# A change to a kernel

A Trainium2 kernel in raw Bass. Each change is traced through the code before it is run; then its result is given, and at the end why.

## The inputs

The reference program's inputs, by name, type and shape:

~~~text
x: float32 [32, 128, 128]
cond_512: float32 [32, 64]
L0_cond_k_aff_w: float32 [128, 64]
L0_cond_k_aff_b: float32 [128]
L0_cond_k_w: float32 [128, 128]
L0_cond_k_b: float32 [128]
L0_cond_o_aff_w: float32 [128, 64]
L0_cond_o_aff_b: float32 [128]
L0_cond_o_w: float32 [128, 128]
L0_cond_o_b: float32 [128]
L0_ffn_Wr: float32 [8, 128]
L0_ffn_br: float32 [8]
L0_ffn_W1: float32 [8, 512, 128]
L0_ffn_b1: float32 [8, 512]
L0_ffn_W2: float32 [8, 128, 512]
L0_ffn_b2: float32 [8, 128]
L0_ffn_ln_w: float32 [128]
L0_ffn_ln_b: float32 [128]
~~~

## The kernel

This version passes the check below. Parts that the changes do not touch are left out, as marked.

~~~python
import math
from contextlib import ExitStack
import concourse.bass as bass
from concourse import mybir
class Chain:
    def __init__(self, engine, sem):
        self.engine, self.sem, self.n = engine, sem, 0
    def __call__(self, ins):
        self.n += 1
        ins.then_inc(self.sem, 1)
        self.engine.wait_ge(self.sem, self.n)
def adaln_ffn(nc, x, xt, heads, small, w1s, w2t, norm, b2, out):
    f32, i32, u32, bf16 = mybir.dt.float32, mybir.dt.int32, mybir.dt.uint32, mybir.dt.bfloat16
    ALU, ACT, AX = mybir.AluOpType, mybir.ActivationFunctionType, mybir.AxisListType
    N, B, F = x.shape
    S = heads.shape[0]
    E, Q = w2t.shape[1], w2t.shape[2]
    FF = 128 * Q
    H = 16
    D = F // H
    J = 4
    C = B // J
    R = H // 2 + 1
    TOP = 2
    K = TOP * J * C + E - 1
    LISTS = C + 1
    CAP = C * J
    OFFSET = E * (E - 1) // 2
    W = F + 2
    NX, NB, NY = 24, 7, 8
    LEAD, AHEAD = 11, 67
    PLACES, START = 8, 2
    P = 3
    FILL = 12
    DEMOD_EPS, LN_EPS = 1e-8, 1e-12
    SCALE = 1.0 / math.sqrt(D)
    NOWHERE = 1.0
    FAR = 65536.0
    def known(r):
        return K if r == LISTS - 1 else TOP * J * (r + 1) - E + 1
    release = [min(r for r in range(LISTS) if n < known(r)) for n in range(K)]
    def home(n):
        r = release[n]
        return n - TOP * J * r + E - 1, r
    def chunk_of(r):
        return min(r, C - 1)
# ... lines 47 to 51 left out
    LAST = q
    TILES = E * CAP + E - 1
    xs = nc.dram_tensor("xs", (TILES * 128, W), f32, kind="Internal").ap()
    yd = nc.dram_tensor("yd", (C * 128 * J * TOP, F), f32, kind="Internal").ap()
    b2d = nc.dram_tensor("b2d", (E, P, F), bf16, kind="Internal").ap()
    with ExitStack() as ctx:
        def sb(name, shape, dt=f32):
            return ctx.enter_context(nc.sbuf_tensor(name, shape, dt))
        def pb(name):
            return ctx.enter_context(nc.psum_tensor(name, [128, 512], f32))
        def sem(name):
            return ctx.enter_context(nc.semaphore(name))
# ... lines 64 to 71 left out
        before = sb("before", [128, 128], bf16)
        ones_b = sb("ones_b", [128, 128], bf16)
# ... lines 74 to 84 left out
        pair = sb("pair", [128, 4 * J * H * H])
        kk = pair[:, 0:4 * J * F].rearrange("p (u j a f) -> p u j a f", u=2, j=J, a=2)
        prob = pair[:, 4 * J * F:8 * J * F].rearrange("p (u j h s) -> p u j h s", u=2, j=J, h=H)
        prod = sb("prod", [128, J, R, F])
        SF = sb("SF", [128, J, 2, H, H])
        mx, rs, rinv = sb("mx", [128, J, H]), sb("rs", [128, J, H]), sb("rinv", [128, J, H])
        av = sb("av", [128, J, H, F])
        lg, top = sb("lg", [128, J, E]), sb("top", [128, J, 8])
        topi = sb("topi", [128, J, 8], u32)
        gap, th = sb("gap", [128, 2, J, TOP]), sb("th", [128, 2, J, TOP])
        pick = sb("pick", [128, 2, TOP, J, E])
        picked = sb("picked", [128, 2, J, E], bf16)
        at2, at3 = sb("at2", [128, J, E]), sb("at3", [128, TOP, J, E])
        row_x = sb("row_x", [128, C, TOP, J], i32)
        region = sb("region", [128, E])
        base = sb("base", [128, C, E])
        ended = sb("ended", [128, E], i32)
        tiled = sb("tiled", [128, E], i32)
        full = sb("full", [128, LISTS + 1, E], i32)
        first = sb("first", [128, LISTS + 1, E])
        earlier = sb("earlier", [128, E, 2, E])
        counted = sb("counted", [128, E, 2 * E])
        tile_gap = sb("tile_gap", [128, 2, 1 + 2 * E])
        change = sb("change", [128, 2, 2 * E])
        chosen = sb("chosen", [128, 2, 2 * E])
        found = sb("found", [128, 2])
        slotno = sb("slotno", [128, LISTS, 2])
        slot_tab = sb("slot_tab", [128, LISTS, 2], i32)
        last_row = sb("last_row", [128, C, E], i32)
        last_tile = sb("last_tile", [128, C, E], i32)
        needed = sb("needed", [128, C])
        through = sb("through", [128, C], i32)
        W1B = FF + Q
        xg = sb("xg", [128, NX, W])
        yb = fill[:, :, :].rearrange("p r f -> p (r f)")[:, 0:NY * F].rearrange("p (n f) -> p n f", n=NY)
        b2_sb = sb("b2_sb", [E, F])
        b2s = sb("b2s", [E, P, F], bf16)
        b2r = [sb(f"b2r{n}", [E, F]) for n in range(2)]
        xgT = sb("xgT", [F, 2, 128])
        w1b = sb("w1b", [F, NB, W1B])
        h = sb("h", [128, 2, Q, 128])
        late = [pair[:, n:n + W1B] for n in range(0, 4 * J * H * H - W1B + 1, W1B)]
        flat = prod[:, :, :, :].rearrange("p j r f -> p (j r f)")
        late += [flat[:, n:n + W1B] for n in range(0, J * R * F - W1B + 1, W1B)]
        LATE = next(n for n in range(K) if chunk_of(release[n]) == C - 1)
        assert K - LATE <= NB + len(late)
        assert TOP * J * (C - 1) + E - 1 <= AHEAD < K - 1
        def up_weights(n):
            if LATE <= n < LATE + len(late):
                return late[n - LATE], None
            m = n if n < LATE else n - len(late)
            return w1b[:, m % NB], m - NB
        left = SF[:, :, :, :, :].rearrange("p j a h s -> p (j a h s)")
        holds = left[:, 0:C * LISTS * E].rearrange("p (c r e) -> p c r e", c=C, r=LISTS)
        shift = left[:, 1024:1024 + LISTS * E].rearrange("p (r e) -> p r e", e=E)
        slot_of = left[:, 1280:1280 + C * E].rearrange("p (c e) -> p c e", e=E)
        spare = kT[:, :, :].rearrange("p j n -> p (j n)")
        stats = spare[:, 0:6 * B].rearrange("p (b k) -> p b k", k=6)
        twice, var, y0, y1, nb = (spare[:, n * B:(n + 1) * B].unsqueeze(2) for n in range(7, 12))
        yg = av[:, :, :, :].rearrange("p j h f -> p (j h f)").rearrange("p (c j t f) -> p c j t f", c=C, j=J, t=TOP)
        res = yg[:, :, :, 1]
        pX, pO, pZ, pR, pG, pY = (pb(n) for n in ("pX", "pO", "pZ", "pR", "pG", "pY"))
        pH = [pb("pH0"), pb("pH1")]
        pOZ = [pO, pZ]
        pxg, py = pG[:, 0:128], pY[:, 0:F]
        plg = pR[:, 0:J * E].rearrange("p (j e) -> p j e", e=E)
        prank = pR[:, 32:32 + J * E].rearrange("p (j e) -> p j e", e=E)
        pcount = pR[:, 64:64 + E]
        def tiles(p):
            return p[:, :].rearrange("p (j n) -> p j n", j=J)
        summed = {C - 1: pX}
        def whole(c):
            return tiles(summed[c]) if c in summed else yg[:, c, :, 0]
        names = ["heads_in", "small_in", "norm_in", "b2_in", "b2_kept", "b2_placed", "w2_in", "filled", "fill_set", "one_set",
                 "const0", "const1", "squared", "b2_split", "style_ps", "style_ready", "dsum_ps", "std_ready",
                 "demod_ready", "xT_ready", "kT_ps", "kT_ready", "k_ps", "kk_ready", "s_ready", "dup_ready", "sf_ready",
                 "dif_ready", "prob_ready", "av_ready", "o_ps", "oT_ready", "z_ps", "zT_ready", "zt_ps", "z_ready",
                 "lg_ps", "gap_ready", "th_ready", "picked_ready", "rank_ps", "placed", "aimed", "weighed",
                 "slots_ready", "xg_ps", "xgT_ready", "h_ps", "h_ready", "y_ps", "y_ready",
                 "res_in", "x_shifted", "y_landed", "needs_ready", "dev_ready", "scaled", "sum_ps", "fin_ready", "out_done", "dve_chain"]
        s = {n: sem(n) for n in names}
        xT_in = [sem(f"xT_in{n}") for n in range(2)]
        scattered = [sem(f"scattered{c}") for c in range(C)]
        xg_in = [sem(f"xg_in{n}") for n in range(NX)]
        w1_in = [sem(f"w1_in{n}") for n in range(NX)]
        y_out = [sem(f"y_out{n}") for n in range(NY)]
        y_in = [sem(f"y_in{c}") for c in range(C)]
        FILLS = -(-TILES // FILL)
        with nc.Block() as block:
            @block.sync
            def _(sp):
                def load(dst, src, done):
                    sp.dma_start(dst, src).then_inc(done, 16)
# ... lines 178 to 194 left out
                def load_tokens(n):
                    p, r = home(n)
                    sp.wait_ge(s["slots_ready"], r + 1)
                    sp.wait_ge(scattered[chunk_of(r)], 16 * TOP * J)
                    if n >= NX:
                        sp.wait_ge(y_out[(n - NX) % NY], 16 * ((n - NX) // NY + 1))
                    tile = sp.value_load(slot_tab[p:p + 1, r, 1:2])
                    load(xg[:, n % NX], xs[bass.ds(tile * 128, 128), :], xg_in[n % NX])
                def load_weights(n):
                    p, r = home(n)
                    sp.wait_ge(s["slots_ready"], r + 1)
                    expert = sp.value_load(slot_tab[p:p + 1, r, 0:1])
                    weights, used = up_weights(n)
                    if used is None:
                        sp.wait_ge(s["s_ready"], C)
                        sp.wait_ge(s["av_ready"], C * J)
                    elif used >= 0:
                        sp.wait_ge(s["h_ready"], used + 1)
                    load(weights, w1s[bass.ds(expert * F, F), :], w1_in[n % NX])
                def results_in(c):
                    if c in until:
                        sp.wait_ge(s["y_landed"], until[c])
                    rows = yd[c * 128 * J * TOP:(c + 1) * 128 * J * TOP, :]
                    load(yg[:, c], rows.rearrange("(p j t) f -> p j t f", j=J, t=TOP), y_in[c])
                def store(c):
                    sp.wait_ge(s["fin_ready"], c + 1)
                    load(out[:, c * J:c * J + J], res[:, c], s["out_done"])
                until = {}
                def slots_needed():
                    sp.wait_ge(s["o_ps"], J * (C + 1))
                    sp.wait_ge(s["needs_ready"], 1)
                    for c0, c in ((0, C // 2 - 1), (C // 2, C - 2), (C - 1, C - 1)):
                        until[c0] = sp.value_load(through[0:1, c:c + 1], min_val=1, max_val=K)
# ... lines 228 to 247 left out
                for u in range(NY):
                    sp.wait_ge(y_out[u], 16 * len(range(u, K, NY)))
                sp.wait_ge(s["out_done"], 16 * C)
            @block.gpsimd
            def _(pool):
                GP = nc.gpsimd
# ... lines 254 to 285 left out
                def scatter(c, t, j):
                    if (t, j) == (0, 0):
                        pool.wait_ge(s["z_ready"], c + 1)
                        pool.wait_ge(s["weighed"], c + 1)
                        pool.wait_ge(s["aimed"], c + 1)
                        if c == 0:
                            pool.wait_ge(s["filled"], 16 * FILLS)
                    index = bass.IndirectOffsetOnAxis(ap=row_x[:, c, t, j:j + 1], axis=0)
                    GP.indirect_dma_start(xs, index, zrow[:, c * J + j, t, :], None).then_inc(scattered[c], 16)
                def results_out(n):
                    pool.wait_ge(s["y_ready"], n + 1)
                    index = bass.IndirectOffsetOnAxis(ap=xg[:, n % NX, F:F + 1].bitcast(i32), axis=0)
                    GP.indirect_dma_start(yd, index, yb[:, n % NY, :], None, bounds_check=C * 128 * J * TOP - 1,
                                          oob_is_err=False).then_inc(y_out[n % NY], 16)
                    if n == LATE:
                        for m in range(LATE - NY, LATE):
                            pool.wait_ge(y_out[m % NY], 16 * (m // NY + 1))
                        pool.sem_inc(s["y_landed"], LATE)
                    elif n > LATE + 1:
                        confirm(n - 2)
                def confirm(n):
                    pool.wait_ge(y_out[n % NY], 16 * (n // NY + 1))
                    pool.sem_inc(s["y_landed"], 1)
                def places(c, a, b):
                    for q in range(c * PLACES + a, c * PLACES + b):
                        if q - 1 in slot_at:
                            results_out(slot_at[q - 1])
# ... lines 313 to 327 left out
            def _(act):
                A = nc.scalar
                act.dma_start(x_in[:, 0], xt[:, 0:J]).then_inc(xT_in[0], 16)
                act.wait_ge(s["one_set"], 1)
                A.activation(one[:, :], one[:, :], ACT.Sqrt)
                def per_batch(c, dst, src, scales, which, bias, done):
                    for j in range(J):
                        b = c * J + j
                        last = A.activation(dst[:, j], src[:, j], ACT.Identity, scale=scales[:, which, b:b + 1],
                                            bias=bias)
                    last.then_inc(done, 1)
                def style_tokens(c):
                    act.wait_ge(xT_in[c % 2], 16 * (c // 2 + 1))
                    if c:
                        act.wait_ge(s["kT_ps"], c)
                    per_batch(c, xT, x_in[:, c % 2], style, 0, 0.0, s["xT_ready"])
                def load_tokens(c):
                    act.wait_ge(s["xT_ready"], c - 1)
                    act.dma_start(x_in[:, c % 2], xt[:, c * J:c * J + J]).then_inc(xT_in[c % 2], 16)
                def demod_keys(c):
                    act.wait_ge(s["kT_ps"], c + 1)
                    per_batch(c, kT, tiles(pX), demod, 0, cols[:, 1:2], s["kT_ready"])
                def keys(c):
                    act.wait_ge(s["k_ps"], c + 1)
                    if c >= 2:
                        act.wait_ge(s["av_ready"], (c - 1) * J)
                    A.copy(kk[:, c % 2], tiles(pX).unsqueeze(2).broadcast_to([128, J, 2, F])
                           ).then_inc(s["kk_ready"], 1)
                def mirror(c):
                    act.wait_ge(s["s_ready"], c + 1)
                    A.copy(SF[:, :, 1, :, 1:H - R + 1], SF[:, :, 0, :, 1:H - R + 1]).then_inc(s["dup_ready"], 1)
                    act.wait_ge(s["dup_ready"], c + 1)
                    whole = SF[:, :, :, :, :]
                    turned = bass.AP(tensor=whole.tensor, offset=whole.offset + R * H + H - R,
                                     ap=[list(whole.ap[0]), [2 * H * H, J], [H, H], [H - 1, H - R]])
                    A.copy(SF[:, :, 0, :, R:H], turned).then_inc(s["sf_ready"], 1)
                def exponent(c):
                    act.wait_ge(s["dif_ready"], c + 1)
                    A.activation(prob[:, c % 2], SF[:, :, 0], ACT.Exp, scale=SCALE).then_inc(s["prob_ready"], 1)
                def style_output(c, j):
                    act.wait_ge(s["o_ps"], J * c + J + j + 1)
                    b = c * J + j
                    A.activation(oT[:, j], tiles(pOZ[j % 2])[:, j], ACT.Identity, scale=style[:, 1, b:b + 1]
                                 ).then_inc(s["oT_ready"], 1)
                def demod_output(c):
                    act.wait_ge(s["z_ps"], c + 1)
                    per_batch(c, zT, tiles(pZ), demod, 1, cols[:, 3:4], s["zT_ready"])
                def outputs(c):
                    act.wait_ge(s["zt_ps"], c + 1)
                    A.copy(zrow[:, c * J:c * J + J, :, 0:F], tiles(pZ).unsqueeze(2).broadcast_to([128, J, TOP, F])
                           ).then_inc(s["z_ready"], 1)
                def route(c):
                    act.wait_ge(s["gap_ready"], c + 1)
                    A.activation(th[:, c % 2], gap[:, c % 2], ACT.Tanh, scale=0.5).then_inc(s["th_ready"], 1)
                def tokens_in(n):
                    act.wait_ge(s["xg_ps"], n + 1)
                    if n >= 2:
                        act.wait_ge(s["h_ps"], n - 1)
                    A.copy(xgT[:, n % 2], pxg).then_inc(s["xgT_ready"], 1)
                def hidden(n):
                    act.wait_ge(s["h_ps"], n + 1)
                    if n >= 2:
                        act.wait_ge(s["y_ps"], n - 1)
                    weights, _ = up_weights(n)
                    for q in range(Q):
                        last = A.activation(h[:, n % 2, q], pH[n % 2][:, 128 * q:128 * q + 128], ACT.Gelu,
                                            bias=weights[:, FF + q:FF + q + 1])
                    last.then_inc(s["h_ready"], 1)
                def results(n):
                    act.wait_ge(s["y_ps"], n + 1)
                    if n >= NY:
                        act.wait_ge(y_out[n % NY], 16 * (n // NY))
                    A.activation(yb[:, n % NY], py, ACT.Copy, scale=xg[:, n % NX, F + 1:F + 2]
                                 ).then_inc(s["y_ready"], 1)
                def places(c, a, b):
                    for q in range(c * PLACES + a, c * PLACES + b):
                        if q + 1 in slot_at:
                            tokens_in(slot_at[q + 1])
                        if q in slot_at:
                            hidden(slot_at[q])
                        if q - 1 in slot_at:
                            results(slot_at[q - 1])
                act.wait_ge(s["style_ready"], 1)
                style_tokens(0)
                act.wait_ge(s["style_ready"], 2)
                A.activation(dtmp[:, :, :], dsum[:, :, :], ACT.Sqrt).then_inc(s["std_ready"], 1)
                act.wait_ge(s["demod_ready"], 1)
                demod_keys(0)
                style_tokens(1)
                keys(0)
                load_tokens(2)
                act.wait_ge(s["const1"], 1)
                for c in range(C + 1):
                    if c:
                        style_output(c - 1, J - 1)
                    places(c, 0, 1)
                    if c:
                        demod_output(c - 1)
                    if c + 3 < C:
                        load_tokens(c + 3)
                    places(c, 1, 2)
                    if c:
                        outputs(c - 1)
                    if c < C:
                        mirror(c)
                    places(c, 2, 3)
                    if c:
                        route(c - 1)
                    places(c, 3, 4)
                    if c < C:
                        exponent(c)
                    places(c, 4, 6)
                    if c + 1 < C:
                        demod_keys(c + 1)
                    places(c, 6, 7)
                    if c + 1 < C:
                        keys(c + 1)
# ... lines 445 to 453 left out
                def scale_results(c):
                    act.wait_ge(s["dev_ready"], 1 + c // (C // 2))
                    for j in range(J):
                        b = c * J + j
                        last = A.activation(res[:, c, j], whole(c)[:, j], ACT.Identity, scale=y1[:, b], bias=nb[:, b])
                    last.then_inc(s["scaled"], 1)
# ... lines 460 to 462 left out
            def _(dve):
                V = nc.vector
                link = Chain(dve, s["dve_chain"])
                V.memset(one[:, :], 1.0).then_inc(s["one_set"], 1)
                dve.wait_ge(s["small_in"], 16)
                V.tensor_tensor(out=sq[:, 0], in0=kwT, in1=kwT, op=ALU.mult)
                V.tensor_tensor(out=sq[:, 1], in0=owT, in1=owT, op=ALU.mult).then_inc(s["squared"], 1)
                dve.wait_ge(s["style_ps"], 1)
                V.tensor_tensor(out=style[:, 0], in0=pO[:, 0:B], in1=cols[:, 0:1].broadcast_to([F, B]), op=ALU.add)
                link(V.tensor_tensor(out=style[:, 1], in0=pO[:, B:2 * B], in1=cols[:, 2:3].broadcast_to([F, B]),
                                     op=ALU.add))
                V.tensor_tensor(out=style2[:, :, :], in0=style[:, :, :], in1=style[:, :, :], op=ALU.mult
                                ).then_inc(s["style_ready"], 1)
                dve.wait_ge(s["dsum_ps"], 1)
                V.tensor_scalar(out=dsum[:, :, :], in0=pZ[:, 0:2 * B].rearrange("p (a b) -> p a b", a=2),
                                scalar1=DEMOD_EPS, scalar2=None, op0=ALU.add).then_inc(s["style_ready"], 1)
                dve.wait_ge(s["std_ready"], 1)
                def rsqrt(out_, v, sd, t):
                    link(V.reciprocal(sd, sd))
                    link(V.tensor_tensor(out=t, in0=sd, in1=v, op=ALU.mult))
                    link(V.tensor_tensor(out=t, in0=t, in1=sd, op=ALU.mult))
                    link(V.tensor_scalar(out=t, in0=t, scalar1=-0.5, scalar2=1.5, op0=ALU.mult, op1=ALU.add))
                    return V.tensor_tensor(out=out_, in0=t, in1=sd, op=ALU.mult)
                rsqrt(demod[:, :, :], dsum[:, :, :], dtmp[:, :, :], style2[:, :, :]).then_inc(s["demod_ready"], 1)
                def window(half, j0, nj, dist):
                    whole = kk[:, :, :, :, :]
                    return bass.AP(tensor=whole.tensor, offset=kk[:, half, j0].offset,
                                   ap=[list(whole.ap[0]), [2 * F, nj], [D, dist], [1, F]])
                def scores(c):
                    dve.wait_ge(s["kk_ready"], c + 1)
                    link(V.tensor_tensor(out=prod[:, :, :, :], in0=tiles(pX).unsqueeze(2).broadcast_to([128, J, R, F]),
                                         in1=window(c % 2, 0, J, R), op=ALU.mult))
                    V.tensor_reduce(out=SF[:, :, 0, :, 0:R].rearrange("p j h s -> p j s h"),
                                    in_=prod[:, :, :, :].rearrange("p j r (h d) -> p j r h d", d=D), axis=AX.X,
                                    op=ALU.add).then_inc(s["s_ready"], 1)
                def split_biases():
                    dve.wait_ge(s["b2_in"], 16)
                    link(V.tensor_copy(b2s[:, 0], b2_sb[:, :]))
                    link(V.tensor_tensor(out=b2r[0][:, :], in0=b2_sb[:, :], in1=b2s[:, 0], op=ALU.subtract))
                    link(V.tensor_copy(b2s[:, 1], b2r[0][:, :]))
                    link(V.tensor_tensor(out=b2r[1][:, :], in0=b2r[0][:, :], in1=b2s[:, 1], op=ALU.subtract))
                    V.tensor_copy(b2s[:, 2], b2r[1][:, :]).then_inc(s["b2_split"], 1)
                def less_max(c):
                    dve.wait_ge(s["sf_ready"], c + 1)
                    link(V.tensor_reduce(out=mx[:, :, :], in_=SF[:, :, 0], axis=AX.X, op=ALU.max))
                    V.tensor_tensor(out=SF[:, :, 0], in0=SF[:, :, 0],
                                    in1=mx[:, :, :].unsqueeze(3).broadcast_to([128, J, H, H]), op=ALU.subtract
                                    ).then_inc(s["dif_ready"], 1)
                def normalise(c):
                    dve.wait_ge(s["prob_ready"], c + 1)
                    p = prob[:, c % 2]
                    link(V.tensor_reduce(out=rs[:, :, :], in_=p, axis=AX.X, op=ALU.add))
                    link(V.reciprocal(rinv[:, :, :], rs[:, :, :]))
                    link(V.tensor_tensor(out=p, in0=p, in1=rinv[:, :, :].unsqueeze(3).broadcast_to([128, J, H, H]),
                                         op=ALU.mult))
                def attend(c, j):
                    dve.wait_ge(s["o_ps"], J * c + j + 1)
                    p = prob[:, c % 2, j].rearrange("p h s -> p s h").unsqueeze(3).broadcast_to([128, H, H, D])
                    v = window(c % 2, j, 1, H)
                    v = bass.AP(tensor=v.tensor, offset=v.offset, ap=[list(v.ap[0]), [D, H], [D, H], [1, D]])
                    V.tensor_tensor(out=av[:, j].rearrange("p s (h d) -> p s h d", d=D), in0=p, in1=v, op=ALU.mult
                                    ).then_inc(s["av_ready"], 1)
                def choose(c):
                    u = c % 2
                    dve.wait_ge(s["lg_ps"], c + 1)
                    if c == 0:
                        dve.wait_ge(s["norm_in"], 16)
                        dve.wait_ge(s["const1"], 1)
                    link(V.tensor_tensor(out=lg[:, :, :], in0=plg, in1=br_row.unsqueeze(1).broadcast_to([128, J, E]),
                                         op=ALU.add))
# ... lines 533 to 542 left out
                    link(V.tensor_tensor(out=pick[:, u],
                                         in0=topi[:, :, 0:TOP].rearrange("p j t -> p t j").unsqueeze(3).broadcast_to(bc),
                                         in1=iota_e[:, :].unsqueeze(1).unsqueeze(1).broadcast_to(bc), op=ALU.is_equal))
                    V.tensor_tensor(out=picked[:, u], in0=pick[:, u, 0], in1=pick[:, u, 1], op=ALU.add
                                    ).then_inc(s["picked_ready"], 1)
                def weigh(c):
                    dve.wait_ge(s["th_ready"], c + 1)
                    V.tensor_scalar(out=zrow[:, c * J:c * J + J, :, F + 1], in0=th[:, c % 2], scalar1=0.5, scalar2=0.5,
                                    op0=ALU.mult, op1=ALU.add).then_inc(s["weighed"], 1)
                def place(c):
                    u = c % 2
                    taken = base[:, c - 1] if c else region[:, :]
                    dve.wait_ge(s["rank_ps"], c + 1)
                    V.tensor_tensor(out=base[:, c], in0=pcount, in1=taken, op=ALU.add)
                    V.tensor_tensor(out=at2[:, :, :], in0=prank, in1=taken.unsqueeze(1).broadcast_to([128, J, E]),
                                    op=ALU.add).then_inc(s["placed"], 1)
                    dve.wait_ge(s["placed"], c + 1)
                    link(V.tensor_tensor(out=at3[:, :, :, :],
                                         in0=at2[:, :, :].unsqueeze(1).broadcast_to([128, TOP, J, E]), in1=pick[:, u],
                                         op=ALU.mult))
                    with nc.allow_low_precision(reason="whole numbers"):
                        V.tensor_reduce(out=row_x[:, c], in_=at3[:, :, :, :], axis=AX.X, op=ALU.add
                                        ).then_inc(s["aimed"], 1)
                def complete(c):
                    link(V.tensor_scalar(out=ended[:, :], in0=base[:, c], scalar1=0.0, scalar2=None, op0=ALU.add))
                    link(V.tensor_scalar(out=full[:, c + 1], in0=ended[:, :], scalar1=7, scalar2=None,
                                         op0=ALU.logical_shift_right))
                def complete_last():
                    link(V.tensor_scalar(out=ended[:, :], in0=base[:, C - 1], scalar1=127.0, scalar2=None,
                                         op0=ALU.add))
                    link(V.tensor_scalar(out=full[:, LISTS], in0=ended[:, :], scalar1=7, scalar2=None,
                                         op0=ALU.logical_shift_right))
                    link(V.tensor_scalar(out=tiled[:, :], in0=full[:, C - 1], scalar1=1.0, scalar2=None, op0=ALU.add))
                    link(V.tensor_tensor(out=full[:, C], in0=tiled[:, :], in1=full[:, LISTS], op=ALU.min))
                def list_slots(n):
                    u = n % 2
                    both = full[:, n:n + 2].rearrange("p a e -> p (a e)")
                    link(V.tensor_tensor(out=counted[:, :, :],
                                         in0=both.unsqueeze(1).broadcast_to([128, E, 2 * E]),
                                         in1=earlier[:, :, :, :].rearrange("p k a e -> p k (a e)"), op=ALU.mult))
                    link(V.tensor_reduce(out=first[:, n + 1], in_=counted[:, :, :], axis=AX.X, op=ALU.add))
                    V.tensor_tensor(out=tile_gap[:, 1 - u, 1:1 + E], in0=full[:, n], in1=first[:, n + 1],
                                    op=ALU.subtract)
                    link(V.tensor_tensor(out=tile_gap[:, u, 1 + E:1 + 2 * E], in0=full[:, n], in1=first[:, n + 1],
                                         op=ALU.subtract))
                    link(V.tensor_tensor(out=change[:, 1], in0=tile_gap[:, u, 1:1 + 2 * E],
                                         in1=tile_gap[:, u, 0:2 * E], op=ALU.subtract))
                    since = first[:, n:n + 2].rearrange("p a e -> p (a e)").unsqueeze(1).broadcast_to([128, 2, 2 * E])
                    link(V.scalar_tensor_tensor(out=chosen[:, :, :], in0=since, scalar=slotno[:, n, 1:2],
                                                in1=change[:, :, :], op0=ALU.is_le, op1=ALU.mult))
# ... lines 593 to 616 left out
                def shift_residual(c):
                    if c == 0:
                        dve.wait_ge(s["res_in"], 16)
                    V.tensor_tensor(out=xall[:, c * J:c * J + J], in0=xall[:, c * J:c * J + J],
                                    in1=lnb.unsqueeze(1).broadcast_to([128, J, F]), op=ALU.add
                                    ).then_inc(s["x_shifted"], 1)
                def total(c):
                    b = c * J
                    if c in summed:
                        dve.wait_ge(s["sum_ps"], 1 + list(summed).index(c))
                    else:
                        dve.wait_ge(y_in[c], 16)
                        dve.wait_ge(s["z_ready"], c + 1)
                        link(V.tensor_tensor(out=yg[:, c, :, 0], in0=yg[:, c, :, 0], in1=yg[:, c, :, 1], op=ALU.add))
                        link(V.tensor_tensor(out=yg[:, c, :, 0], in0=yg[:, c, :, 0], in1=zrow[:, b:b + J, 0, 0:F],
# ... lines 632 to 651 left out
                def finish(c):
                    dve.wait_ge(s["scaled"], c + 1)
                    link(V.tensor_tensor(out=res[:, c], in0=res[:, c], in1=lnw.unsqueeze(1).broadcast_to([128, J, F]),
                                         op=ALU.mult))
                    dve.wait_ge(s["x_shifted"], c + 1)
                    V.tensor_tensor(out=res[:, c], in0=res[:, c], in1=xall[:, c * J:c * J + J], op=ALU.add
                                    ).then_inc(s["fin_ready"], 1)
                def combine():
                    for c0 in range(0, C, C // 2):
                        for c in range(c0, c0 + C // 2):
                            last = total(c)
                        link(last)
                        inverse_deviations(c0, c0 + C // 2)
                    for c in range(C):
                        finish(c)
# ... lines 667 to 692 left out
            def _(pe):
                PE = nc.tensor
                def transpose(dst, src, n=128):
                    return PE.transpose(dst, src, ident[0:n, 0:n])
                pe.wait_ge(s["heads_in"], 16)
                PE.matmul(pO[:, 0:B], affT[:, 0], condT, start=True, stop=True)
                PE.matmul(pO[:, B:2 * B], affT[:, 1], condT, start=True, stop=True).then_inc(s["style_ps"], 1)
                def project(c):
                    pe.wait_ge(s["xT_ready"], c + 1)
                    if c:
                        pe.wait_ge(s["s_ready"], c)
                    PE.matmul(pX[:, :], kwT, xT[:, :, :].rearrange("p j n -> p (j n)"), start=True, stop=True
                              ).then_inc(s["kT_ps"], 1)
                def keys(c):
                    pe.wait_ge(s["kT_ready"], c + 1)
                    for j in range(J):
                        last = transpose(tiles(pX)[:, j], kT[:, j])
                    last.then_inc(s["k_ps"], 1)
                def gather_heads(c, j):
                    if J * c + j >= 2:
                        pe.wait_ge(s["oT_ready"], J * c + j - 1)
                    if c and j == 1:
                        pe.wait_ge(s["z_ready"], c)
                    pe.wait_ge(s["av_ready"], J * c + j + 1)
                    for d in range(H):
                        last = PE.matmul(tiles(pOZ[j % 2])[:, j], av[:, j, d], ident[:, :], start=d == 0, stop=d == H - 1,
                                         is_transpose=True)
                    last.then_inc(s["o_ps"], 1)
                def project_out(c):
                    pe.wait_ge(s["oT_ready"], J * c + J)
                    if c:
                        pe.wait_ge(s["z_ready"], c)
                    PE.matmul(pZ[:, :], owT, oT[:, :, :].rearrange("p j n -> p (j n)"), start=True, stop=True
                              ).then_inc(s["z_ps"], 1)
                def outputs(c):
                    pe.wait_ge(s["zT_ready"], c + 1)
                    if c:
                        pe.wait_ge(s["placed"], c)
                    for j in range(J):
                        last = PE.matmul(plg[:, j], zT[:, j], wrT, start=True, stop=True)
                    last.then_inc(s["lg_ps"], 1)
                    for j in range(J):
                        last = transpose(tiles(pZ)[:, j], zT[:, j])
                    last.then_inc(s["zt_ps"], 1)
                def ranks(c):
                    u = c % 2
                    pe.wait_ge(s["picked_ready"], c + 1)
                    PE.matmul(prank, before[:, :], picked[:, u], start=True, stop=False)
                    for j in range(J - 1):
                        PE.matmul(prank[:, j + 1:J], ones_b[:, :],
                                  picked[:, u, j:j + 1].broadcast_to([128, J - 1 - j, E]), start=False,
                                  stop=j == J - 2)
                    for j in range(J):
                        last = PE.matmul(pcount, ones_b[:, :], picked[:, u, j], start=j == 0, stop=j == J - 1)
                    last.then_inc(s["rank_ps"], 1)
                expert_of = {}
                def tokens_in(n):
                    p, c = home(n)
                    pe.wait_ge(xg_in[n % NX], 16 * (n // NX + 1))
                    if n:
                        pe.wait_ge(s["xgT_ready"], n)
                    transpose(pxg, xg[:, n % NX, 0:F]).then_inc(s["xg_ps"], 1)
                    expert_of[n] = nc.values_load(slot_tab[p:p + 1, c, 0:1], (mybir.EngineType.PE,), min_val=0, max_val=E - 1,
                                              skip_runtime_bounds_check_because="worked out from counts")
                def up(n):
                    u = n % 2
                    weights, _ = up_weights(n)
                    pe.wait_ge(s["xgT_ready"], n + 1)
                    pe.wait_ge(w1_in[n % NX], 16 * (n // NX + 1))
                    if n >= 2:
                        pe.wait_ge(s["h_ready"], n - 1)
                    for q in range(Q):
                        last = PE.matmul(pH[u][:, 128 * q:128 * q + 128], weights[:, 128 * q:128 * q + 128],
                                         xgT[:, u], start=True, stop=True)
                    last.then_inc(s["h_ps"], 1)
                def down(n):
                    u, expert = n % 2, expert_of.pop(n)
                    if n == 0:
                        pe.wait_ge(s["b2_placed"], 16)
                        pe.wait_ge(s["w2_in"], 16)
                    pe.wait_ge(s["h_ready"], n + 1)
                    if n:
                        pe.wait_ge(s["y_ready"], n)
                    w = w2T[:, :, :, :].rearrange("p e q f -> p (e q f)")
                    for q in range(Q):
                        PE.matmul(py, h[:, u, q], w[:, bass.ds(expert * (Q * F) + q * F, F)], start=q == 0, stop=False)
                    bias = b2p[:, :, :].rearrange("p e f -> p (e f)")
                    PE.matmul(py, ones_b[:, :], bias[:, bass.ds(expert * F, F)], start=False, stop=True
                              ).then_inc(s["y_ps"], 1)
                def places(c, a, b):
                    for q in range(c * PLACES + a, c * PLACES + b):
                        if q + 1 in slot_at:
                            tokens_in(slot_at[q + 1])
                        if q in slot_at:
                            up(slot_at[q])
                        if q - 1 in slot_at:
                            down(slot_at[q - 1])
                pe.wait_ge(s["small_in"], 16)
                pe.wait_ge(s["squared"], 1)
                pe.wait_ge(s["style_ready"], 1)
                PE.matmul(pZ[:, 0:B], sq[:, 0], style2[:, 0], start=True, stop=True)
                PE.matmul(pZ[:, B:2 * B], sq[:, 1], style2[:, 1], start=True, stop=True).then_inc(s["dsum_ps"], 1)
                project(0)
                pe.wait_ge(s["const1"], 1)
                keys(0)
                pe.sem_inc(s["o_ps"], J)
                for c in range(C + 1):
                    if c:
# ... lines 801 to 823 left out
                def sums(c):
                    pe.wait_ge(y_in[c], 16)
                    for n, part in enumerate((yg[:, c, :, 0], yg[:, c, :, 1], zrow[:, c * J:c * J + J, 0, 0:F])):
                        last = PE.matmul(tiles(summed[c]), ident[:, :], part, start=n == 0, stop=n == 2)
                    last.then_inc(s["sum_ps"], 1)
                pe.wait_ge(s["s_ready"], C)
                pe.wait_ge(s["z_ready"], C)
                for c in summed:
                    sums(c)
def kernel(**inputs):
# ... lines 834 to 839 left out
    E, FF, F = W1.shape
# ... lines 841 to 855 left out
    for name, a in laid.items():
        a = _np.ascontiguousarray(a)
        arrays[f"in_{name}_dram"] = a
        args.append(nc.dram_tensor(f"in_{name}_dram", a.shape, _mybir.dt.from_np(a.dtype), kind="ExternalInput").ap())
    B, N, _ = x.shape
    y = nc.dram_tensor("out_dram", (N, B, F), _mybir.dt.float32, kind="ExternalOutput").ap()
# ... lines 862 to 865 left out
~~~

## The check

Each version is built for the chip and then run in the instruction-level simulator with its race detector on. The run must end, and the outputs must be finite and agree with the reference within bounds. A version can fail by a data race, a semaphore race, a deadlock, NaN or inf, wrong values, a read of memory that it has not written, or a refusal by the build. The simulator fills memory that was never written with NaN and refuses most reads of bytes that still belong to an earlier tile.

## Change 1, to the kernel above

~~~diff
--- before.py
+++ after.py
@@ -97,7 +97,7 @@
         at2, at3 = sb("at2", [128, J, E]), sb("at3", [128, TOP, J, E])
         row_x = sb("row_x", [128, C, TOP, J], i32)
         region = sb("region", [128, E])
-        base = sb("base", [128, C, E])
+        base = sb("base", [128, C, E], i32)
         ended = sb("ended", [128, E], i32)
         tiled = sb("tiled", [128, E], i32)
         full = sb("full", [128, LISTS + 1, E], i32)
@@ -146,7 +146,7 @@
         pX, pO, pZ, pR, pG, pY = (pb(n) for n in ("pX", "pO", "pZ", "pR", "pG", "pY"))
         pH = [pb("pH0"), pb("pH1")]
         pOZ = [pO, pZ]
-        pxg, py = pG[:, 0:128], pY[:, 0:F]
+        pxg, py = ([p[:, u * 128:u * 128 + 128] for u in range(2)] for p in (pG, pY))
         plg = pR[:, 0:J * E].rearrange("p (j e) -> p j e", e=E)
         prank = pR[:, 32:32 + J * E].rearrange("p (j e) -> p j e", e=E)
         pcount = pR[:, 64:64 + E]
@@ -157,7 +157,7 @@
             return tiles(summed[c]) if c in summed else yg[:, c, :, 0]
         names = ["heads_in", "small_in", "norm_in", "b2_in", "b2_kept", "b2_placed", "w2_in", "filled", "fill_set", "one_set",
                  "const0", "const1", "squared", "b2_split", "style_ps", "style_ready", "dsum_ps", "std_ready",
-                 "demod_ready", "xT_ready", "kT_ps", "kT_ready", "k_ps", "kk_ready", "s_ready", "dup_ready", "sf_ready",
+                 "demod_ready", "xT_ready", "kT_ps", "kT_ready", "k_ps", "kk_ready", "own_ready", "s_ready", "dup_ready", "sf_ready",
                  "dif_ready", "prob_ready", "av_ready", "o_ps", "oT_ready", "z_ps", "zT_ready", "zt_ps", "z_ready",
                  "lg_ps", "gap_ready", "th_ready", "picked_ready", "rank_ps", "placed", "aimed", "weighed",
                  "slots_ready", "xg_ps", "xgT_ready", "h_ps", "h_ready", "y_ps", "y_ready",
@@ -353,6 +353,7 @@
                         act.wait_ge(s["av_ready"], (c - 1) * J)
                     A.copy(kk[:, c % 2], tiles(pX).unsqueeze(2).broadcast_to([128, J, 2, F])
                            ).then_inc(s["kk_ready"], 1)
+                    A.activation(prod[:, :, 0], tiles(pX), ACT.Square).then_inc(s["own_ready"], 1)
                 def mirror(c):
                     act.wait_ge(s["s_ready"], c + 1)
                     A.copy(SF[:, :, 1, :, 1:H - R + 1], SF[:, :, 0, :, 1:H - R + 1]).then_inc(s["dup_ready"], 1)
@@ -383,7 +384,7 @@
                     act.wait_ge(s["xg_ps"], n + 1)
                     if n >= 2:
                         act.wait_ge(s["h_ps"], n - 1)
-                    A.copy(xgT[:, n % 2], pxg).then_inc(s["xgT_ready"], 1)
+                    A.copy(xgT[:, n % 2], pxg[n % 2]).then_inc(s["xgT_ready"], 1)
                 def hidden(n):
                     act.wait_ge(s["h_ps"], n + 1)
                     if n >= 2:
@@ -397,7 +398,7 @@
                     act.wait_ge(s["y_ps"], n + 1)
                     if n >= NY:
                         act.wait_ge(y_out[n % NY], 16 * (n // NY))
-                    A.activation(yb[:, n % NY], py, ACT.Copy, scale=xg[:, n % NX, F + 1:F + 2]
+                    A.activation(yb[:, n % NY], py[n % 2], ACT.Copy, scale=xg[:, n % NX, F + 1:F + 2]
                                  ).then_inc(s["y_ready"], 1)
                 def places(c, a, b):
                     for q in range(c * PLACES + a, c * PLACES + b):
@@ -426,10 +427,10 @@
                     if c + 3 < C:
                         load_tokens(c + 3)
                     places(c, 1, 2)
-                    if c:
-                        outputs(c - 1)
                     if c < C:
                         mirror(c)
+                    if c:
+                        outputs(c - 1)
                     places(c, 2, 3)
                     if c:
                         route(c - 1)
@@ -484,14 +485,15 @@
                     link(V.tensor_scalar(out=t, in0=t, scalar1=-0.5, scalar2=1.5, op0=ALU.mult, op1=ALU.add))
                     return V.tensor_tensor(out=out_, in0=t, in1=sd, op=ALU.mult)
                 rsqrt(demod[:, :, :], dsum[:, :, :], dtmp[:, :, :], style2[:, :, :]).then_inc(s["demod_ready"], 1)
-                def window(half, j0, nj, dist):
+                def window(half, j0, nj, dist, r0=0):
                     whole = kk[:, :, :, :, :]
-                    return bass.AP(tensor=whole.tensor, offset=kk[:, half, j0].offset,
+                    return bass.AP(tensor=whole.tensor, offset=kk[:, half, j0].offset + r0 * D,
                                    ap=[list(whole.ap[0]), [2 * F, nj], [D, dist], [1, F]])
                 def scores(c):
                     dve.wait_ge(s["kk_ready"], c + 1)
-                    link(V.tensor_tensor(out=prod[:, :, :, :], in0=tiles(pX).unsqueeze(2).broadcast_to([128, J, R, F]),
-                                         in1=window(c % 2, 0, J, R), op=ALU.mult))
+                    link(V.tensor_tensor(out=prod[:, :, 1:R], in0=tiles(pX).unsqueeze(2).broadcast_to([128, J, R - 1, F]),
+                                         in1=window(c % 2, 0, J, R - 1, 1), op=ALU.mult))
+                    dve.wait_ge(s["own_ready"], c + 1)
                     V.tensor_reduce(out=SF[:, :, 0, :, 0:R].rearrange("p j h s -> p j s h"),
                                     in_=prod[:, :, :, :].rearrange("p j r (h d) -> p j r h d", d=D), axis=AX.X,
                                     op=ALU.add).then_inc(s["s_ready"], 1)
@@ -564,8 +566,7 @@
                         V.tensor_reduce(out=row_x[:, c], in_=at3[:, :, :, :], axis=AX.X, op=ALU.add
                                         ).then_inc(s["aimed"], 1)
                 def complete(c):
-                    link(V.tensor_scalar(out=ended[:, :], in0=base[:, c], scalar1=0.0, scalar2=None, op0=ALU.add))
-                    link(V.tensor_scalar(out=full[:, c + 1], in0=ended[:, :], scalar1=7, scalar2=None,
+                    link(V.tensor_scalar(out=full[:, c + 1], in0=base[:, c], scalar1=7, scalar2=None,
                                          op0=ALU.logical_shift_right))
                 def complete_last():
                     link(V.tensor_scalar(out=ended[:, :], in0=base[:, C - 1], scalar1=127.0, scalar2=None,
@@ -749,9 +750,9 @@
                 def tokens_in(n):
                     p, c = home(n)
                     pe.wait_ge(xg_in[n % NX], 16 * (n // NX + 1))
-                    if n:
-                        pe.wait_ge(s["xgT_ready"], n)
-                    transpose(pxg, xg[:, n % NX, 0:F]).then_inc(s["xg_ps"], 1)
+                    if n >= 2:
+                        pe.wait_ge(s["xgT_ready"], n - 1)
+                    transpose(pxg[n % 2], xg[:, n % NX, 0:F]).then_inc(s["xg_ps"], 1)
                     expert_of[n] = nc.values_load(slot_tab[p:p + 1, c, 0:1], (mybir.EngineType.PE,), min_val=0, max_val=E - 1,
                                               skip_runtime_bounds_check_because="worked out from counts")
                 def up(n):
@@ -771,13 +772,13 @@
                         pe.wait_ge(s["b2_placed"], 16)
                         pe.wait_ge(s["w2_in"], 16)
                     pe.wait_ge(s["h_ready"], n + 1)
-                    if n:
-                        pe.wait_ge(s["y_ready"], n)
+                    if n >= 2:
+                        pe.wait_ge(s["y_ready"], n - 1)
                     w = w2T[:, :, :, :].rearrange("p e q f -> p (e q f)")
                     for q in range(Q):
-                        PE.matmul(py, h[:, u, q], w[:, bass.ds(expert * (Q * F) + q * F, F)], start=q == 0, stop=False)
+                        PE.matmul(py[u], h[:, u, q], w[:, bass.ds(expert * (Q * F) + q * F, F)], start=q == 0, stop=False)
                     bias = b2p[:, :, :].rearrange("p e f -> p (e f)")
-                    PE.matmul(py, ones_b[:, :], bias[:, bass.ds(expert * F, F)], start=False, stop=True
+                    PE.matmul(py[u], ones_b[:, :], bias[:, bass.ds(expert * F, F)], start=False, stop=True
                               ).then_inc(s["y_ps"], 1)
                 def places(c, a, b):
                     for q in range(c * PLACES + a, c * PLACES + b):
~~~

### Trace

1. Hunks in order.
- `base` becomes i32.
- `pxg` and `py` become two 128-column views each, of `pG` and of `pY`.
- The semaphore `own_ready` is added.
- ACT `keys` gains a Square from `pX` into `prod[:, :, 0]`.
- ACT `tokens_in` and `results` read view `n % 2`.
- ACT runs `mirror(c)` before `outputs(c - 1)`.
- `window` gains `r0`; `scores` multiplies shifts 1 to R-1 only and then waits on `own_ready`.
- `complete` drops its copy to `ended` and shifts `base` directly.
- PE `tokens_in` and `down` wait one tile less and write view `n % 2`.

2. `base` as i32. `place` writes `pcount + taken` for whole counts, and float arithmetic is exact below 2^24. `taken` is `region` (f32) for c = 0 and i32 afterwards; VectorE converts integer inputs on load. The shift by 7 then reads integers, as it did through `ended`. Is the write of `base[:, c]` finished before `complete(c)` reads it? The write itself carries no increment, but `dve.wait_ge(s["placed"], c + 1)` follows the next DVE instruction, and the DVE queue is strict FIFO with a drain between operations. Another reader, in `count_needed`, is left out.

3. Shapes of the views. `pxg` was 128 columns on 128 partitions and was copied to `xgT[:, n % 2]`, which has F partitions, so F = 128 (D = 8). Hence `py[u]` is still F wide. View 0 is bytes 0-511 and view 1 is bytes 512-1023 of one 2 KiB bank, because `pb` allocates `[128, 512]` f32, exactly one bank. So `pxg[0]` and `pxg[1]` share bank `pG`, and `py[0]` and `py[1]` share bank `pY`.

4. The Square. It writes slot r = 0 of `prod`, and DVE writes slots 1 to 8, so the bytes are disjoint. Could the Square of chunk c overwrite `prod` while the reduce of c-1 reads it? PE `project(c)` waits `s_ready >= c`, then come `kT_ps`, `kT_ready`, `k_ps`, and ACT waits `k_ps >= c + 1`; the reduce of c-1 is therefore done. The reduce of c waits `own_ready >= c + 1` and the link covers slots 1 to 8. `project(c + 1)` rewrites `pX` only after `s_ready >= c + 1`, so after the Square. The late loads into `prod` wait `s_ready >= C`. Shift 0 of `window` was the key itself, so its square is the right value.

5. Bank use of `pX`. The copy raises `kk_ready`; from there ACT runs the Square, reading `tiles(pX)`, and DVE runs the multiply, also reading `tiles(pX)`. Nothing orders those two. Earlier the only ACT read in `keys` preceded `kk_ready`. The Trainium skill, on PSUM, counts a ScalarE read with a VectorE read of one bank and quadrant as a collision. Both reads cover all 128 partitions. Whether the detector treats two reads as a conflict is not shown, so this is a first candidate only.

6. `window` with `r0 = 1`: offset D = 8, then 8 shifts of 8, then 128 wide. The last element is 8 + 56 + 127 = 191, inside the 256 of one `a f` pair.

7. The swap. `mirror(c)` waits `s_ready >= c + 1`. Does `scores(c)` need `z_ready = c`, which now comes after it? Its printed inputs are `kk_ready` and `own_ready`, both raised by `keys(c)` in the preceding trip. The printed `project` and `keys` on PE wait on no `z_ready` either. The trip orders of DVE and PE are left out, so a cycle through those cannot be excluded, but no printed line makes one.

8. `tokens_in` on PE. For n = 0 and 1 there is no wait; for n = 2 it waits `xgT_ready >= 1`, the copy of tile 0. ACT's `tokens_in(1)` reads `pxg[1]` on `xg_ps >= 2`. Can PE transpose tile 2 into `pxg[0]` during that copy? With consecutive places, PE runs `tokens_in(1), up(0)`, then `tokens_in(2), up(1), down(0)`. `up(0)` waits only `xgT_ready >= 1`; the wait for tile 1's copy, `xgT_ready >= 2`, sits in `up(1)`, after the transpose of tile 2. In the middle, n = 42 waits `xgT_ready >= 41`, and the copy of tile 41 may still be reading. The bytes differ, but the bank and quadrants are the same.

9. `down` on PE. `down(n)` waits `h_ready >= n + 1` and `y_ready >= n - 1`. ACT at place n runs `tokens_in(n + 1)`, `hidden(n)`, `results(n - 1)`. So the increment from `hidden(n)` releases PE's `down(n)` into `py[n % 2]` just as ACT moves on to `results(n - 1)`, which reads `py[(n - 1) % 2]`. Does another PE wait stand between? `up(n + 1)` waits `xgT_ready >= n + 2`, which ACT raises before `hidden(n)`, so before `results(n - 1)`. For most tiles nothing closes it. For most tiles the removed `pe.wait_ge(s["y_ready"], n)` was the only ordering. At n = K-1 the same holds.

10. Does the start flag in `down(n)` harm values? It clears bits over the whole bank, not data, and the group of n-1 had stopped before `y_ps`. Only the access conflict remains. The Trainium skill's PSUM rule is to guard by bank and quadrant, not address: a TensorE write beside a ScalarE read raises a collision even at disjoint columns.

11. Is the rest of the kernel laid out on that footing? `gather_heads` writes distinct columns `[:, j]`, yet alternates `pO` and `pZ` and waits for the copy of j-2, which only bank sharing requires. `outputs` waits `placed` before writing `plg`, though `prank` and `pcount` are other columns. The new halves leave that discipline.

12. Ranking. Step 9 is met on nearly every tile, since the increment from `hidden(n)` releases PE's `down(n)` just as ACT moves on to `results(n - 1)`; step 8 is the same fault on `pG`. Step 5 is a read-read overlap that occurs earlier in time but may not be counted. Values and space stay sound on the printed lines. The forecast is a PSUM bank conflict between PE writes and ACT reads on `pG` or `pY`, or already on `pX`. The doubt that remains is a detector that compares bytes only, in which case the printed lines would hold.

Verdict before the run: it fails with a data race (chance of passing: 24 in 100).

### Result

The version failed with a data race.

~~~text
PsumBankConflict: PSUM bank conflict (core 0): DVE READ(pX) and the earlier Activation READ(pX) both use PSUM bank 0, partitions 0-31, and nothing orders them: the earlier instruction is Activation instruction #17 and engine DVE is only synchronized with Activation instructions through #16.
Prior Instruction I-2385 : ACT Activation out=[dt.float32@prod_set:[[4608, 128], [1152, 4], [1, 128]]] in=[dt.float32@pX_set:[[512, 128], [1, 512]], 0, 1, 0] func=ActivationFunctionType.Square  update:S[own_ready]++1
Current Instruction I-3595 : DVE TensorTensor wait:S[kk_ready]>=1 out=[dt.float32@prod_set+128:[[4608, 128], [1152, 4], [1, 1024]]] in=[dt.float32@pX_set:[[512, 128], [128, 4], [0, 8], [1, 128]], dt.float32@pair_set+8:[[4096, 128], [256, 4], [8, 8], [1, 128]]] op=AluOpType.mult  update:S[dve_chain]++1
~~~

## Trying a fix

Step 5 holds: Activation #17, the Square behind `own_ready`, and DVE's multiply, released by `kk_ready` through #16, read `pX`, bank 0, unordered. Reading `kk` spares DVE a wait. Steps 8 and 9 hold for `pG`, `pY`; with all eight banks allocated, the two PE waits must return.

~~~diff
--- before.py
+++ after.py
@@ -354,5 +354,6 @@
                     A.copy(kk[:, c % 2], tiles(pX).unsqueeze(2).broadcast_to([128, J, 2, F])
                            ).then_inc(s["kk_ready"], 1)
-                    A.activation(prod[:, :, 0], tiles(pX), ACT.Square).then_inc(s["own_ready"], 1)
+                    act.wait_ge(s["kk_ready"], c + 1)
+                    A.activation(prod[:, :, 0], kk[:, c % 2, :, 0], ACT.Square).then_inc(s["own_ready"], 1)
                 def mirror(c):
                     act.wait_ge(s["s_ready"], c + 1)
@@ -751,6 +752,6 @@
                     p, c = home(n)
                     pe.wait_ge(xg_in[n % NX], 16 * (n // NX + 1))
-                    if n >= 2:
-                        pe.wait_ge(s["xgT_ready"], n - 1)
+                    if n:
+                        pe.wait_ge(s["xgT_ready"], n)
                     transpose(pxg[n % 2], xg[:, n % NX, 0:F]).then_inc(s["xg_ps"], 1)
                     expert_of[n] = nc.values_load(slot_tab[p:p + 1, c, 0:1], (mybir.EngineType.PE,), min_val=0, max_val=E - 1,
@@ -773,6 +774,6 @@
                         pe.wait_ge(s["w2_in"], 16)
                     pe.wait_ge(s["h_ready"], n + 1)
-                    if n >= 2:
-                        pe.wait_ge(s["y_ready"], n - 1)
+                    if n:
+                        pe.wait_ge(s["y_ready"], n)
                     w = w2T[:, :, :, :].rearrange("p e q f -> p (e q f)")
                     for q in range(Q):
~~~

The Square now reads the exact f32 copy in SBUF, after that copy is complete, so ACT leaves `pX` before DVE enters. `own_ready` still precedes the reduce and hence the late loads into `pair` and `prod`. The restored waits order `pG` and `pY` for every tile. No space or semaphore is added. What remains is `base` as i32 in left-out readers and the swap against left-out trip orders; both look harmless on the printed lines. Chance of passing: 86 in 100.

The patched version passed the check.

The run confirms that the kernel passes with all three edits; the patched version was not run on a chip. The `pX` edit cures the fault shown. The restored PE waits give up the overlap meant for `pG` and `pY`, leaving the two views without it. No run tested them alone, so "must return" is argued from the code. Another place would be `scores`, with the `own_ready` wait before the multiply.

## Why change 1 failed

The rule comes from the message and from the Trainium skill's PSUM page, which agree: two engines' accesses to one bank and quadrant conflict when nothing orders them, a ScalarE read against a VectorE read included. Before the change, the ACT read in `keys` was the copy whose own increment released DVE. The skill page adds that on a chip such a collision raises an error and that colliding reads mostly return wrong data; this kernel was not run on one.

The trace in hindsight. Step 5 decided it but held it as "a first candidate only"; step 12 ranked the bank sharing in `pG` and `pY` above it. The result settles the doubt in step 5: two reads count. Both instructions read the same bytes of `pX`, so the run does not show whether disjoint columns of one bank count, which is the doubt in step 12. Recounted: the views are bytes 0-511 and 512-1023 of one bank, and step 6's start at offset 8 agrees with the message's `pair_set+8`.

Steps 8 and 9 named a second fault, which no run showed: the check stopped at `pX`, and the patched version keeps the views but has the old waits back. Steps 2 and 7 rested partly on left-out lines; the patched version keeps `base` as i32 and the swap, and it passed with both.

To carry over. When an instruction that accesses a PSUM bank is added after the increment that releases another engine to the same bank and quadrant, check that something orders the two engines' accesses, even if both only read. Otherwise take the new instruction's operand from elsewhere, as the patch does with `kk`.
